# A change to a kernel

A Trainium2 kernel in raw Bass. Each change is traced through the code before it is run; then its result is given, and at the end why.

## The inputs

The reference program's inputs, by name, type and shape:

~~~text
x: float32 [16, 64, 128]
ctx_1024: float32 [16, 64, 128]
mask_BxS2_ik0: int32 [16, 64]
L0_xattn_w_q: float32 [128, 128]
L0_xattn_w_kv: float32 [128, 256]
L0_xattn_w_proj: float32 [128, 128]
L0_xattn_b_proj: float32 [128]
L0_xattn_g_x: float32 [128]
L0_xattn_b_x: float32 [128]
L0_xattn_g_kv: float32 [128]
L0_xattn_b_kv: float32 [128]
L0_ffn_Wq: float32 [16, 128, 64]
L0_ffn_Wk: float32 [16, 128, 64]
L0_ffn_Wv: float32 [16, 8, 128, 64]
L0_ffn_Wo: float32 [16, 8, 64, 128]
L0_ffn_Wsel_v: float32 [16, 8, 128]
L0_ffn_Wsel_o: float32 [16, 8, 128]
L0_ffn_ln1_g: float32 [128]
L0_ffn_ln1_b: float32 [128]
L0_ffn_ln2_g: float32 [128]
L0_ffn_ln2_b: float32 [128]
L0_ffn_W1: float32 [128, 512]
L0_ffn_b1: float32 [512]
L0_ffn_W2: float32 [512, 128]
L0_ffn_b2: float32 [128]
~~~

## The kernel

This version passes the check below. Parts that the changes do not touch are left out, as marked.

~~~python
from contextlib import ExitStack
import numpy as np
import concourse.bass as bass
from concourse import mybir
F32 = mybir.dt.float32
F32R = mybir.dt.float32r
BF16 = mybir.dt.bfloat16
I32 = mybir.dt.int32
ALU = mybir.AluOpType
ACT = mybir.ActivationFunctionType
AX_X = mybir.AxisListType.X
P = 128
BATCH, SEQ, DIM = 16, 64, 128
TILES = BATCH * SEQ // P
XH, XD = 16, 8
H, HD, E = 16, 64, 8
HP = H // 2
NROT, HALF_ROT = 32, 16
FF = 512
HALVES, HTOK = 2, 512
HT = HTOK // P
QUARTERS, QTOK = 4, 256
QT = QTOK // P
QUADS = H // 4
SPLITS = 3
RING = 6
EPS = 1e-5
FILL = 1e9
C_ID, C_BLK, C_COS, C_SIN, C_RANK, C_END = 0, 128, 132, 164, 196, 204
C_COLS, C_ROWS = C_END, C_END + 16
C_ALL = C_ROWS + 3 * DIM
def constants():
    c = np.zeros((P, C_END), np.float32)
    c[:, C_ID:C_ID + P] = np.eye(P)
    own = np.arange(P)[:, None] // XD % 4 == np.arange(4)[None]
# ... lines 36 to 44 left out
    for pair in range(2):
        for e in range(E):
            for half in range(2):
                rows = (row // 32 == 2 * pair + half) & (row % 32 < 8 * SPLITS) & (row % 8 == e)
# ... lines 49 to 51 left out
    for _ in range(SPLITS):
        part = (fill.view(np.uint32) & 0xFFFF0000).view(np.float32)
# ... lines 54 to 59 left out
    def __init__(self, sem, per, first=0):
        self.sem, self.per, self.first = sem, per, first
    def at(self, i, k=None):
        return i * self.per + (self.per if k is None else k) + self.first
class QuarterCount:
    def __init__(self, shared, last, per):
        self.shared, self.last, self.per = shared, last, per
    def of(self, n):
        return self.last if n == QUARTERS - 1 else self.shared
    def at(self, n, k=None):
        before = 0 if n == QUARTERS - 1 else n * self.per
        return self.of(n), before + (self.per if k is None else k)
# ... lines 72 to 75 left out
def layout(inputs, const):
# ... lines 77 to 79 left out
    ff = {n: a["L0_ffn_" + n] for n in ("Wq", "Wk", "Wv", "Wo", "Wsel_v", "Wsel_o", "W1", "W2", "b1")}
# ... lines 81 to 84 left out
    rows = [np.broadcast_to(a["L0_" + n], (P, DIM)) for n in ("xattn_b_proj", "ffn_ln2_g", "ffn_ln2_b")]
# ... lines 86 to 96 left out
def build(nc, x, ctx_in, mask, w_x, Wq, Wk, Wv, Wo, Wsel, W1, W2, const_params, const_sel, const_fill, const_idb,
          out):
    st = ExitStack()
    with st:
        def sb(name, shape, dt=F32):
            return st.enter_context(nc.sbuf_tensor(name, shape, dt))
        def sem(name, per=1, first=0):
            return Count(st.enter_context(nc.semaphore(name)), per, first)
        def quarter_sem(name, per=1):
            shared, last = (st.enter_context(nc.semaphore(name + end)) for end in ("", "_last"))
# ... lines 107 to 109 left out
        ident = cst[:, C_ID:C_ID + P]
# ... lines 111 to 125 left out
        rows = params[:, C_ROWS:C_ROWS + 3 * DIM].rearrange("p (a d) -> p a d", a=3)
# ... lines 127 to 130 left out
        x_all = sb("x_all", [P, TILES, DIM])
        c_all = sb("c_all", [P, TILES, DIM])
        src_all, x2_all = c_all, x_all
# ... lines 134 to 149 left out
        x_att = sb("x_att", [P, XH, SEQ])
# ... lines 151 to 178 left out
        gy = sb("gy", [P, 4, E, HD])
        f_rc = sb("f_rc", [P, H])
        tail_bn = sb("tail_bn", [P, 2, QUARTERS, QT, 6])
        tail_mv = sb("tail_mv", [P, 2, QUARTERS, QT, 2])
        tail_ve = sb("tail_ve", [P, 2, QUARTERS, 2, QT])
        with ExitStack() as phase_1:
            def sb_1(name, shape, dt=F32):
                return phase_1.enter_context(nc.sbuf_tensor(name, shape, dt))
# ... lines 187 to 195 left out
        g_hi = sb("g_hi", [P, 4, HTOK], F32R)
        g_lo = sb("g_lo", [P, 4, HTOK], F32R)
# ... lines 198 to 204 left out
        ps = st.enter_context(nc.psum_tensor("ps", [P, 8, 512], F32))
        Y = [ps[:, 0, :], ps[:, 1, :]]
        A = ps[:, 2:4, :].rearrange("p a b -> p (a b)")
        T = ps[:, 4:6, :].rearrange("p a b -> p (a b)")
        X = ps[:, 6:8, :].rearrange("p a b -> p (a b)")
# ... lines 210 to 213 left out
        beside_room = Room(
# ... lines 215 to 218 left out
            v=v[:, :, HD - XD - 1:HD], p=p_f, mx=f_mx, att=att, rc=f_rc,
            X=ps[:, 0:2, :].rearrange("p a b -> p (a b)"), X0=ps[:, 0, :], X1=ps[:, 1, :])
# ... lines 221 to 223 left out
        def go_part(k):
            return go3[:, :, :, k, :]
        def proj(half):
# ... lines 227 to 232 stand in the diff
            return ps[:, 3 if i == TILES - 1 else 4, 0:2 * P].bitcast(BF16)
        def at_room(j):
            return beside_room if isinstance(j, int) and j == 1 else room
        loads = {n: sem("ld_" + n) for n in
                 ["sel", "x", "ctx", "mask", "vec", "xw", "qk", "wsel", "ff", "idb"]}
        ld_wv = [sem(f"ld_wv{k}") for k in range(H // 2)]
        ld_wo = [sem(f"ld_wo{k}") for k in range(HP)]
# ... lines 240 to 247 left out
        xs_ot, xs_otc, xs_pj, xs_x2 = sem("xs_ot"), sem("xs_otc"), sem("xs_pj"), sem("xs_x2")
        xs_b, xs_keep = sem("xs_b"), sem("xs_keep")
        fs_bn, fs_mv, fs_r, fs_src = sem("fs_bn"), sem("fs_mv"), sem("fs_r", 4), sem("fs_src")
# ... lines 251 to 254 left out
        f_go, f_gt, f_got, f_rot = sem("f_go", 5), sem("f_gt"), sem("f_got"), sem("f_rot", 4)
        f_raq, f_rak = sem("f_raq", 2), sem("f_rak", 2)
        f_qt, f_kt, f_qb, f_kb = sem("f_qt"), sem("f_kt"), sem("f_qb"), sem("f_kb")
        f_s, f_m, f_e = sem("f_s"), sem("f_m"), sem("f_e")
# ... lines 259 to 264 stand in the diff
        PER_PAIR = E - DIRECT
        SPLIT_STEPS = HP * PER_PAIR
        LATE = 2
        VEC_LOADS, FF_LOADS = 2, 2
        p_res, p_bc, p_gm, p_main = sem("p_res"), sem("p_bc", STEPS), sem("p_gm", STEPS), sem("p_main", STEPS)
# ... lines 270 to 277 stand in the diff
                    if s - TAIL_SHIFT * n == t:
                        tail(n, k)
        def late_tails(steps, tail):
            for k in range(steps):
                tail(QUARTERS - 2, k)
                tail(QUARTERS - 1, k)
# ... lines 284 to 286 left out
        def direct(s):
            return step(s)[2] < DIRECT
        def splits(s):
            return sum(not direct(t) for t in range(s + 1))
        t_acc, t_rt, t_bn, t_mv = [quarter_sem(*a) for a in (("t_acc",), ("t_rt",), ("t_bn", QT), ("t_mv", QT))]
        t_half = quarter_sem("t_half")
        t_r, t_z, t_zt, t_y1 = [quarter_sem(*a) for a in (("t_r", 2), ("t_z", QT), ("t_zt",), ("t_y1",))]
        t_h, t_relu, t_o = [quarter_sem(*a) for a in (("t_h", 4), ("t_relu", 4), ("t_o",))]
        t_z2, t_z2t, u_bn = [quarter_sem(*a) for a in (("t_z2",), ("t_z2t",), ("u_bn", QT))]
        u_mv, u_r, u_g = [quarter_sem(*a) for a in (("u_mv", QT), ("u_r", 2), ("u_g", QT))]
        u_out, u_st, u_x2 = quarter_sem("u_out", QT), quarter_sem("u_st", 16), sem("u_x2")
        block = st.enter_context(nc.Block())
        def first(i):
            return isinstance(i, int) and i == 0
# ... lines 301 to 314 stand in the diff
        att_flat, qT_flat = att[:, :, :].rearrange("p h s -> p (h s)"), q_T[:].rearrange("p k s -> p (k s)")
        wide_q, wide_k = [w[:].rearrange("p h n -> p (h n)") for w in (Wq_sb, Wk_sb)]
        r1T, y1T, z2T = att_flat[:, 0:HTOK], att_flat[:, HTOK:2 * HTOK], qT_flat[:, 0:HTOK]
        hT = [w[:, HTOK * k:HTOK * k + HTOK] for w in (wide_q, wide_k) for k in range(2)]
        z_t = x_p[:, 0:8, :].rearrange("p h s -> p (h s)")
        z2_t = x_qd[:].rearrange("p b a h s -> p (b a h s)").rearrange("p (t d) -> p t d", t=HT)
        @block.sync
        def _(sp):
            sp.dma_start(x_all[:], x).then_inc(loads["x"].sem, 16)
            sp.dma_start(c_all[:], ctx_in).then_inc(loads["ctx"].sem, 16)
            sp.dma_start(params[:], const_params).then_inc(loads["vec"].sem, 16)
            sp.dma_start(fill_row[:], const_fill).then_inc(loads["vec"].sem, 16)
            sp.dma_start(xw[:], w_x).then_inc(loads["xw"].sem, 16)
# ... lines 328 to 337 left out
            sp.dma_start(W1_sb, W1).then_inc(loads["ff"].sem, 16)
            sp.dma_start(W2_sb, W2).then_inc(loads["ff"].sem, 16)
# ... lines 340 to 349 left out
        def _(pe):
# ... lines 351 to 362 left out
            def x_scores(j, half):
# ... lines 364 to 368 left out
                def eight_heads(g0, g1):
                    for k in range(4):
                        pair, b = k // 2, k % 2
                        for g in (g0, g1):
                            at = SEQ * (2 * (2 * g + pair) + b)
                            mm = pe.matmul(r.X[:, at:at + SEQ],
# ... lines 375 to 388 left out
            def x_ptrans(j):
                r = at_room(j)
                pe.wait_ge(xs_e.sem, xs_e.at(j))
                for k in range(8):
                    mm = pe.transpose(r.X[:, P * k:P * k + P], r.p[:, 2 * k:2 * k + 2, :].rearrange(
                        "p h s -> p (h s)"), ident)
                mm.then_inc(xs_pt.sem, 1)
            def x_values(j, half):
# ... lines 397 to 399 left out
                for k in range(XH // 2 * half, XH // 2 * (half + 1)):
                    for b in range(2):
                        h = (k + XH // 2 * b) % XH
                        rows = slice(SEQ * b, SEQ * b + SEQ)
                        mm = pe.matmul(x_o_bank(r, h)[rows, (XD + 1) * (h % 8):(XD + 1) * (h % 8 + 1)],
# ... lines 405 to 415 left out
            def g_transpose(g):
                pe.wait_ge(fs_src.sem, fs_src.at(g))
                pe.transpose(X1[:, 3 * P:4 * P], src_all[:, g, :], ident).then_inc(g_tp.sem, 1)
# ... lines 419 to 421 left out
            def f_project(i, half):
                w, dst, done = ((Wq_sb, T, f_q), (Wk_sb, A, f_k))[half]
                pe.wait_ge(g_srcT.sem, g_srcT.at(i))
                if i > 0 and half == 0:
                    pe.wait_ge(f_att.sem, f_att.at(i, 0))
                if i > 0 and half == 1:
                    pe.wait_ge(f_e.sem, f_e.at(i, 0))
                for c in range(2):
# ... lines 430 to 435 stand in the diff
                if h >= 2:
                    pe.wait_ge(f_vg.sem, f_vg.at(i, h - 1))
                if h == 0:
                    pe.wait_ge(f_low.sem, f_low.at(i))
                    if first(i):
                        pe.wait_ge(xs_x2.sem, xs_x2.at(1))
# ... lines 442 to 447 left out
            def f_turn(i, half, dst, done):
                added = (f_raq, f_rak)[half]
                pe.wait_ge(added.sem, added.at(i))
                for k in range(8):
                    mm = pe.transpose(dst[:, P * k:P * k + P],
# ... lines 453 to 463 left out
            def f_scores(i, half):
# ... lines 465 to 467 left out
                for n in range(HP * half, HP * (half + 1)):
                    for a in range(2):
                        k, b = (n + HP * a) % H // 2, n % 2
                        rows, at = slice(HD * a, HD * a + HD), SEQ * (2 * k + b)
                        mm = pe.matmul(A[rows, at:at + SEQ], q_T[rows, k, SEQ * b:SEQ * b + SEQ],
# ... lines 473 to 475 left out
            def f_ptrans(i):
# ... lines 477 to 479 left out
                for k in range(8):
                    mm = pe.transpose(T[:, P * k:P * k + P], p_f[:, 2 * k:2 * k + 2, :].rearrange(
                        "p h s -> p (h s)"), ident)
                mm.then_inc(f_pt.sem, 1)
            def d_gtrans(i):
# ... lines 485 to 487 left out
                if i == TILES - 1:
                    pe.wait_ge(f_otev.sem, f_otev.at(i))
                for q in range(QUADS):
                    mm = pe.transpose(gt_bank(i)[:, P * q:P * q + P], go3[:, q].rearrange("p h s e -> p (h s e)"),
                                      identb[:])
                mm.then_inc(f_gt.sem, 1)
# ... lines 494 to 500 stand in the diff
                    if half == 1:
                        pe.wait_ge(f_pvh.sem, f_pvh.at(i, bank + 1))
                    for k in range(4 * bank, 4 * bank + 4):
                        for b in range(2):
                            a, rows = (b + half) % 2, slice(SEQ * b, SEQ * b + SEQ)
                            at = P * (k % 4) + SEQ * b
                            mm = pe.matmul(oT_banks(i)[HD * a:HD * a + HD, bank, at:at + SEQ],
                                           v[rows, 2 * k + a, :], att[rows, 2 * k + a, :], start=True, stop=True)
                    if half == 0:
                        mm.then_inc(f_pvh.sem, 1)
                if half == 1:
# ... lines 512 to 524 stand in the diff
                f_value(i, 0)
                f_value(i, 1)
                if i > 0:
# ... lines 528 to 565 left out
                    x_values(x, 0)
                    x_values(x, 1)
                f_value(i, 14)
# ... lines 569 to 574 stand in the diff
            pe.wait_ge(loads["vec"].sem, 16 * VEC_LOADS)
            pe.wait_ge(loads["xw"].sem, 16)
            x_transpose(0)
# ... lines 578 to 591 left out
            pe.wait_ge(loads["wsel"].sem, 16)
            g_logits(0)
            pe.wait_ge(loads["qk"].sem, 32)
# ... lines 595 to 600 left out
            pe.wait_ge(loads["idb"].sem, 16)
            tile(0, None, 1, 2)
            for i in range(1, TILES - 2):
                tile(i, i - 1, i + 1, i + 2)
# ... lines 605 to 613 stand in the diff
                              goT_all[rows, quad, hf * HTOK:(hf + 1) * HTOK], start=True,
                              stop=True).then_inc(p_bc.sem, 1)
            def by_head(hf, w, moving, first_pass=False, last_pass=False):
                for a in range(2):
                    rows = slice(HD * a, HD * a + HD)
                    mm = pe.matmul(acc[hf][a], w[rows], moving[rows], start=first_pass and a == 1, stop=last_pass,
                                   skip_group_check=True)
                return mm
            def main(hf, s):
                quad, pair, e = step(s)
# ... lines 624 to 630 stand in the diff
                    pe.wait_ge(p_hi.sem, p_hi.at(hf, q + 1))
                    by_head(hf, lo, g_hi[:, q % 4, :])
                    by_head(hf, hi, g_hi[:, q % 4, :]).then_inc(p_main.sem, 1)
            def low(hf, s):
                q = splits(s) - 1
                quad, pair, e = step(s)
# ... lines 637 to 660 stand in the diff
                    mm = pe.transpose(tail_banks(n)[0][:, P * t:P * t + P], src[:, P * t:P * t + P], ident)
                mm.then_inc(done.of(n), 1)
            def tail_rows(n):
# ... lines 664 to 669 stand in the diff
                turn_back(z_t[:, columns(n)], t_z, n, t_zt)
            def tail_last(n):
                turn_back(z2T[:, columns(n)], t_z2, n, t_z2t)
            def tail_hidden(n, k):
                if k == 0:
                    pe.wait_ge(*t_y1.at(n))
                if n < QUARTERS - 2 and k >= 1:
                    pe.wait_ge(*t_relu.at(n, k))
                if n >= QUARTERS - 2 and k >= 2:
                    pe.wait_ge(*t_relu.at(n, k - 1))
                pe.matmul(tail_banks(n)[1][k % 2], W1_sb[:, P * k:P * k + P], y1T[:, columns(n)], start=True,
                          stop=True).then_inc(t_h.of(n), 1)
            def tail_second(n, k):
                pe.wait_ge(*t_relu.at(n, k + 1))
                mm = pe.matmul(tail_banks(n)[0], W2_sb[:, k, :], hT[k][:, columns(n)], start=(k == 0), stop=(k == 3))
                if k == 3:
                    mm.then_inc(t_o.of(n), 1)
            def tail(n, k):
                if k == 0:
                    tail_rows(n)
                elif k == 1:
                    tail_columns(n)
                elif k < 6:
                    tail_hidden(n, k - 2)
                elif k < 10:
                    tail_second(n, k - 6)
# ... lines 696 to 719 stand in the diff
            def x_norm(j):
                r = at_room(j)
# ... lines 722 to 726 left out
            def x_exp(j):
                r = at_room(j)
                act.wait_ge(xs_mx.sem, xs_mx.at(j))
                for h in range(XH):
                    e = act.activation(r.p[:, h, :], r.X[:, SEQ * h:SEQ * h + SEQ], ACT.Exp, bias=r.mx[:, h:h + 1])
# ... lines 732 to 814 left out
            def round_wo(k):
                act.wait_ge(ld_wo[k].sem, 16)
                act.activation(wo_part[0][:, k, DIRECT:E, :], wo_now[:, k, DIRECT:E, :], ACT.Copy).then_inc(
                    wo_rounded.sem, 1)
# ... lines 819 to 897 left out
            round_wo(2)
            round_wo(3)
            def experts(hf, beside):
                for s in range(STEPS):
                    if not direct(s):
                        q = splits(s) - 1
# ... lines 904 to 910 stand in the diff
                act.activation(y1T[:, columns(n)], tail_banks(n)[0], ACT.Identity, bias=COL["ln1_b"],
                               scale=COL["ln1_g"]).then_inc(t_y1.of(n), 1)
            def tail_relu(n, k):
                act.wait_ge(*t_h.at(n, k + 1))
                act.activation(hT[k][:, columns(n)], tail_banks(n)[1][k % 2], ACT.Relu,
                               bias=b1_sb[:, k:k + 1]).then_inc(t_relu.of(n), 1)
            def tail(n, k):
                if k == 0:
                    tail_gain(n)
# ... lines 920 to 935 stand in the diff
            late_tails(5, tail)
        @block.vector
        def _(dve):
            def x_stats(lo, hi):
                for j in range(lo, hi):
                    dve.bn_stats(x_bn[:, 0, j, :], x_all[:, j, :]).then_inc(xs_bn.sem, 1)
# ... lines 942 to 946 left out
            def x_bias(j):
                if not first(j):
# ... lines 949 to 992 left out
                def at(step):
                    turn = start <= step < end
                    if turn and step >= 3:
                        dve.wait_ge(g_top.sem, g_top.at(g, step - 2))
                    return turn
# ... lines 998 to 1018 left out
            def f_rope(i, half):
                a = slice(H * half, H * half + H)
                part = proj(half)[:, :, 0:NROT]
                dve.wait_ge(f_qkev.sem, f_qkev.at(i, half + 1))
                dve.tensor_tensor(rot_s[:, a, :], part, sin_t.unsqueeze(1).broadcast_to([P, H, NROT]),
                                  ALU.mult).then_inc(f_rot.sem, 1)
                dve.tensor_tensor((part, rot_ck)[half], part, cos_t.unsqueeze(1).broadcast_to([P, H, NROT]),
                                  ALU.mult).then_inc(f_rot.sem, 1)
            def f_rot_q(i):
                h, part = HALF_ROT, proj(0)[:, :, 0:NROT]
                dve.wait_ge(f_rot.sem, f_rot.at(i, 2))
                dve.tensor_tensor(qk[:, 0:H, 0:h], part[:, :, 0:h], rot_s[:, 0:H, h:2 * h], ALU.add).then_inc(f_raq.sem, 1)
                dve.tensor_tensor(qk[:, 0:H, h:2 * h], part[:, :, h:2 * h], rot_s[:, 0:H, 0:h],
                                  ALU.add).then_inc(f_raq.sem, 1)
            def f_gate_value(i, h):
# ... lines 1034 to 1048 stand in the diff
            def d_divide(i):
                dve.wait_ge(f_sm.sem, f_sm.at(i))
                dve.reciprocal(f_rc[:].rearrange("p (k a) -> p a k", a=2), ps[:, 2:4, 0:HP]).then_inc(f_rcs.sem, 1)
                dve.wait_ge(f_rcs.sem, f_rcs.at(i))
                dve.tensor_tensor(go_n[:], gate[:, i % 2, 1], f_rc[:].unsqueeze(2).broadcast_to([P, H, E]),
                                  ALU.mult).then_inc(f_go.sem, 1)
            def d_go_rest(i):
                dve.wait_ge(f_go.sem, f_go.at(i, 2))
                dve.tensor_tensor(go_quads, go_quads, go_part(0), ALU.subtract).then_inc(f_go.sem, 1)
            def d_go_low(i):
                dve.wait_ge(f_go.sem, f_go.at(i, 4))
                dve.tensor_tensor(go_part(2), go_quads, go_part(1), ALU.subtract).then_inc(f_go.sem, 1)
            def tile(i, d, g, x):
                if d is not None:
                    d_sum(d)
# ... lines 1064 to 1112 left out
                if g is not None:
                    g_top2(g, 10, 11)
                f_gate_value(i, 14)
# ... lines 1116 to 1122 stand in the diff
                    x_bias(x)
            def wv_low(k):
                dve.wait_ge(wv_rounded.sem, k + 1)
                dve.tensor_tensor(wv_lo[:, 2 * k:2 * k + 2, :], wv_raw[:, 2 * k:2 * k + 2, :],
                                  wv_hi[:, 2 * k:2 * k + 2, :].bitcast(F32), ALU.subtract).then_inc(wv_split_dve.sem, 1)
            dve.wait_ge(loads["x"].sem, 16)
            dve.wait_ge(loads["ctx"].sem, 16)
            x_stats(0, HEAD_TILES)
            dve.wait_ge(loads["mask"].sem, 16)
            dve.tensor_scalar(keep_k[:], mask_k, 0.0, None, ALU.not_equal).then_inc(set_dve.sem, 1)
            dve.tensor_scalar(masked[:], mask_k, 0.0, None, ALU.is_equal).then_inc(set_dve.sem, 1)
            dve.wait_ge(loads["vec"].sem, 16 * VEC_LOADS)
# ... lines 1135 to 1153 left out
            x_end(1)
            tile(0, None, 1, 2)
            for i in range(1, TILES - 2):
# ... lines 1157 to 1166 stand in the diff
                dve.wait_ge(*t_half.at(n))
                dve.tensor_tensor(r1T[:, columns(n)], acc[n // 2][1][:, columns(n)], r1T[:, columns(n)],
                                  ALU.add).then_inc(t_acc.of(n), 1)
            def tail_stats(n, k, ready, bn, mv):
                dve.wait_ge(*ready.at(n))
                for t in range(QT):
                    dve.bn_stats(tail_bn[:, k, n, t, :], tail_banks(n)[0][:, P * t:P * t + P]).then_inc(bn.of(n), 1)
                dve.wait_ge(*bn.at(n))
                for t in range(QT):
                    dve.bn_aggr(tail_mv[:, k, n, t, :], tail_bn[:, k, n, t, :]).then_inc(mv.of(n), 1)
            def tail_center(n):
                dve.wait_ge(*t_mv.at(n))
                dve.wait_ge(*t_r.at(n))
                for t in range(QT):
                    dve.tensor_scalar(z_t[:, columns(n)][:, P * t:P * t + P], tail_banks(n)[0][:, P * t:P * t + P],
                                      tail_mv[:, 0, n, t, 0:1], tail_ve[:, 0, n, 1, t:t + 1],
                                      ALU.subtract, ALU.mult).then_inc(t_z.of(n), 1)
            def tail_second(n):
                dve.wait_ge(*t_o.at(n))
                dve.scalar_tensor_tensor(out=z2T[:, columns(n)], in0=tail_banks(n)[0], scalar=COL["b2"],
                                         in1=y1T[:, columns(n)], op0=ALU.add, op1=ALU.add).then_inc(t_z2.of(n), 1)
            def tail_gain(n):
                dve.wait_ge(*u_mv.at(n))
                for t in range(QT):
                    dve.scalar_tensor_tensor(out=z_t[:, columns(n)][:, P * t:P * t + P],
# ... lines 1192 to 1209 stand in the diff
                elif k == 1:
                    tail_center(n)
                elif k == 2:
                    tail_second(n)
                elif k == 3:
                    tail_stats(n, 1, t_z2t, u_bn, u_mv)
# ... lines 1216 to 1229 stand in the diff
                    if s >= RING and direct(s - RING):
# ... lines 1231 to 1261 stand in the diff
                t = slice(lo, hi)
                var, ve, r = x_mv[:, :, t, 1], x_ve[:, :, t], x_r[:, :, t]
                width = hi - lo
# ... lines 1265 to 1267 left out
                pool.tensor_tensor(ve, var, eps, ALU.add).then_inc(xs_r.sem, 1)
                for k, (dst, a, b, op) in enumerate((
                        (r, ve, power, ALU.pow), (ve[:, 0], var[:, 0], r[:, 0], ALU.mult),
                        (ve[:, 0], ve[:, 0], r[:, 0], ALU.mult), (ve[:, 0], ve[:, 0], eps[:, 0], ALU.add),
                        (ve[:, 0], ve[:, 0], power[:, 0], ALU.pow), (r[:, 0], ve[:, 0], r[:, 0], ALU.mult))):
# ... lines 1273 to 1279 left out
            def f_rstd(j):
# ... lines 1281 to 1286 left out
                pool.tensor_tensor(f_ve[:, 2:3], f_ve[:, 2:3], f_ve[:, 1:2], ALU.mult).then_inc(fs_r.sem, 1)
            def g_gates(g):
                pool.wait_ge(g_top.sem, g_top.at(g))
                pool.tensor_tensor(oh1[:], oh1[:], oh2[:], ALU.add).then_inc(g_gate.sem, 1)
                pool.wait_ge(g_gate.sem, g_gate.at(g, 1))
                if not first(g):
                    pool.wait_ge(f_gate.sem, f_gate.at(g, 0))
                pool.tensor_tensor(gate_next[:].rearrange("p a h e -> p (a h) e"), oh1[:], sg[:],
                                   ALU.mult).then_inc(g_gate.sem, 1)
            def f_rot_k(i):
                h, a = HALF_ROT, slice(H, 2 * H)
                pool.wait_ge(f_rot.sem, f_rot.at(i))
                pool.tensor_tensor(qk[:, a, 0:h], rot_ck[:, :, 0:h], rot_s[:, a, h:2 * h], ALU.add).then_inc(f_rak.sem, 1)
# ... lines 1300 to 1311 stand in the diff
                                   ALU.add).then_inc(f_es.sem, 1)
            def tile(i, d, g, x):
                if g is not None:
# ... lines 1315 to 1349 left out
            def tail_rstd(n, k, mv, r):
                pool.wait_ge(*mv.at(n))
                pool.tensor_tensor(tail_ve[:, k, n, 0, :], tail_mv[:, k, n, :, 1], eps_t[:, 0:QT],
                                   ALU.add).then_inc(r.of(n), 1)
                pool.wait_ge(*r.at(n, 1))
                pool.tensor_tensor(tail_ve[:, k, n, 1, :], tail_ve[:, k, n, 0, :], powers[:, 0:QT],
                                   ALU.pow).then_inc(r.of(n), 1)
            def experts(hf, beside):
                for s in range(STEPS):
                    if not direct(s):
                        q = splits(s) - 1
# ... lines 1361 to 1367 stand in the diff
                if k == 0:
                    tail_rstd(n, 0, t_mv, t_r)
                else:
                    tail_rstd(n, 1, u_mv, u_r)
            experts(0, lambda s: None)
            experts(1, lambda s: early_tails(s, ((0, 4), (1, 27)), tail))
            late_tails(2, tail)
# ... lines 1375 to 1396 left out
~~~

## The check

Each version is built for the chip and then run in the instruction-level simulator with its race detector on. The run must end, and the outputs must be finite and agree with the reference within bounds. A version can fail by a data race, a semaphore race, a deadlock, NaN or inf, wrong values, a read of memory that it has not written, or a refusal by the build. The simulator fills memory that was never written with NaN and refuses most reads of bytes that still belong to an earlier tile.

## Change 1, to the kernel above

~~~diff
--- before.py
+++ after.py
@@ -227,6 +227,8 @@
             return (T, A)[half].rearrange("p (h n) -> p h n", h=H)
         def sum_bank(a):
             return ps[:, 2 + a, 0:HP]
+        def last_sum_bank(a):
+            return ps[:, 3 + a, 0:HP]
         def oT_banks(i):
             return ps[:, 3:5, :] if i == TILES - 1 else ps[:, 4:6, :]
         def gt_bank(i):
@@ -259,6 +261,9 @@
         f_pt, f_att, f_pv, f_rcs = sem("f_pt"), sem("f_att"), sem("f_pv"), sem("f_rcs")
         f_add, f_sm, f_otev, f_pvh = sem("f_add"), sem("f_sm"), sem("f_otev"), sem("f_pvh", 2)
         f_y, f_vg, f_es = sem("f_y", H), sem("f_vg", H), sem("f_es", 3 * H // 2)
+        f_esd = sem("f_esd")
+        SUM_ON_DVE = (5, 7)
+        ON_POOL = [pair for pair in range(HP) if pair not in SUM_ON_DVE]
         STEPS = HP * E
         DIRECT = 3
         ORDER = ((0, 3, 4, 1, 5, 6, 2, 7), (3, 0, 4, 5, 1, 6, 7, 2))
@@ -270,8 +275,14 @@
         wo_rounded, wo_split, p_hi = sem("wo_rounded"), sem("wo_split"), sem("p_hi", SPLIT_STEPS)
         p_lo, p_low = sem("p_lo", SPLIT_STEPS), sem("p_low", SPLIT_STEPS)
         WO_PIECES = H // 2
-        TAIL_SHIFT = 31
+        TAIL_SHIFT = 29
         AHEAD = 4
+        PE_AT = (3, 4, 7, 22, 28)
+        DVE_AT = (1, 9, 14, 17)
+        ACT_AT = (6, 11, 15, 24)
+        ROUND_AT = (9, 16, 26, 34)
+        LOW_AT = (3, 6, 10, 12, 18, 20, 25, 29, 36, 38, 44, 46)
+        BIAS_AT = (50, 52)
         def early_tails(s, at, tail):
             for n in range(2):
                 for k, t in at:
@@ -301,14 +312,14 @@
         out_tok = out.rearrange("(t b) s d -> (b s) t d", b=2)
         wo_part = [w[:, :, :].rearrange("p (a b) n -> p a (b n)", b=2).rearrange("p a (e n) -> p a e n", e=E)
                    for w in (wo_hi, wo_lo)]
-        g_ring = [gy[:, k, :, :].rearrange("p e n -> p (e n)") for k in range(4)]
-        g_ring += [x_att[:, 8 * k:8 * k + 8, :].rearrange("p h s -> p (h s)") for k in range(RING - 4)]
+        g_ring = [x_att[:, 8 * k:8 * k + 8, :].rearrange("p h s -> p (h s)") for k in range(RING - 4)]
+        g_ring += [gy[:, k, :, :].rearrange("p e n -> p (e n)") for k in range(4)]
         wo_now = big_w[:, :, :].rearrange("p (a b) n -> p a (b n)", b=2).rearrange("p a (e n) -> p a e n", e=E)
         LAST_SPLIT = max(s for s in range(STEPS) if not direct(s))
-        acc = [(ps[:, 0, :], ps[:, 5, :]), (ps[:, 3, :], ps[:, 4, :])]
-        BC = [ps[:, 1, :], ps[:, 6, :], ps[:, 7, :], ps[:, 2, :]]
+        acc = [(ps[:, 6, :], ps[:, 7, :]), (ps[:, 3, :], ps[:, 4, :])]
+        BC = [ps[:, 2, :], ps[:, 0, :], ps[:, 1, :], ps[:, 5, :]]
         def tail_banks(n):
-            a, h0, h1 = (1, 6, 7) if n == QUARTERS - 1 else (0, 5, 2) if n == QUARTERS - 2 else (0, 5, 5)
+            a, h0, h1 = (0, 1, 5) if n == QUARTERS - 1 else (6, 7, 2) if n == QUARTERS - 2 else (6, 7, 7)
             return ps[:, a, 0:QTOK], [ps[:, h0, 0:QTOK], ps[:, h1, 0:QTOK]]
         def columns(n):
             return slice(n % 2 * QTOK, (n % 2 + 1) * QTOK)
@@ -430,6 +441,12 @@
                     mm = pe.matmul(dst[:, 512 * c:512 * c + 512], srcT[:, i % 2],
                                    w[:, 8 * c:8 * c + 8, :].rearrange("p h s -> p (h s)"), start=True, stop=True)
                 mm.then_inc(done.sem, 1)
+            def residual(hf):
+                if hf == 0:
+                    pe.wait_ge(xs_x2.sem, xs_x2.at(TILES - 1))
+                for t in range(HT):
+                    pe.matmul(acc[hf][0][:, P * t:P * t + P], src_all[:, HT * hf + t, :], ident, start=(t == 0),
+                              stop=False, skip_group_check=True)
             def f_value(i, h):
                 if h < 2 and not first(i):
                     pe.wait_ge(f_vg.sem, f_vg.at(i, h - 1))
@@ -494,7 +511,11 @@
             def d_values(i, half):
                 if half == 0:
                     pe.wait_ge(f_att.sem, f_att.at(i))
-                    pe.wait_ge(f_es.sem, f_es.at(i))
+                    if i == TILES - 1:
+                        pe.wait_ge(f_es.sem, f_es.at(i, 3 * len(ON_POOL)))
+                        pe.wait_ge(f_esd.sem, len(SUM_ON_DVE))
+                    else:
+                        pe.wait_ge(f_es.sem, f_es.at(i))
                     if not (isinstance(i, int) and i == TILES - 1):
                         pe.wait_ge(f_raq.sem, f_raq.at(i + 1))
                 for bank in range(2):
@@ -512,13 +533,16 @@
                     mm.then_inc(f_pv.sem, 1)
             def d_sums(i):
                 pe.wait_ge(f_add.sem, f_add.at(i))
+                if i == TILES - 1:
+                    pe.wait_ge(f_otev.sem, f_otev.at(i))
                 if not (isinstance(i, int) and i == TILES - 1):
                     pe.wait_ge(f_rot.sem, f_rot.at(i + 1))
                 by_batch = f_sum[:, :].rearrange("p (k b) -> p b k", b=2)
                 for a in range(2):
                     own = slice(HD * a, HD * a + HD)
                     for b in range(2):
-                        mm = pe.matmul(sum_bank(a)[SEQ * b:SEQ * b + SEQ, :], ident[own, own], by_batch[own, b, :],
+                        bank = last_sum_bank(a) if i == TILES - 1 else sum_bank(a)
+                        mm = pe.matmul(bank[SEQ * b:SEQ * b + SEQ, :], ident[own, own], by_batch[own, b, :],
                                        start=True, stop=True)
                 mm.then_inc(f_sm.sem, 1)
             def tile(i, d, g, x):
@@ -569,6 +593,8 @@
                 if x is not None:
                     x_otrans(x)
                 f_value(i, 15)
+                if i == TILES - 1:
+                    residual(0)
                 f_ptrans(i)
                 if x is not None:
                     x_out(x)
@@ -605,9 +631,15 @@
             tile(TILES - 2, TILES - 3, TILES - 1, None)
             tile(TILES - 1, TILES - 2, None, None)
             def spread_two(hf, s):
+                if hf == 1 and s < 4:
+                    pe.wait_ge(p_gm.sem, p_gm.at(0, STEPS + s - 2))
                 if s >= 4:
                     pe.wait_ge(p_gm.sem, p_gm.at(hf, s - 2))
                 for k in (s, s + 1):
+                    if hf == 0 and k in (1, 2):
+                        pe.wait_ge(f_vg.sem, f_vg.at(TILES - 1, H - 2 + k))
+                    if hf == 0 and k == 3:
+                        pe.wait_ge(f_att.sem, f_att.at(TILES - 1))
                     quad, pair, e = step(k)
                     rows = slice(HD * pair, HD * pair + HD)
                     pe.matmul(BC[k % 4], sel[rows, pair * E + e, :],
@@ -624,7 +656,7 @@
                 hp = 2 * quad + pair
                 if direct(s):
                     pe.wait_ge(p_gm.sem, p_gm.at(hf, s + 1))
-                    by_head(hf, wo_now[:, hp, e, :], g_ring[s % RING], s == 0).then_inc(p_main.sem, 1)
+                    by_head(hf, wo_now[:, hp, e, :], g_ring[(STEPS * hf + s) % RING], s == 0).then_inc(p_main.sem, 1)
                 else:
                     q = splits(s) - 1
                     hi, lo = [w[:, hp, e, :] for w in wo_part]
@@ -637,24 +669,22 @@
                 pe.wait_ge(p_lo.sem, p_lo.at(hf, q + 1))
                 by_head(hf, wo_part[0][:, 2 * quad + pair, e, :], g_lo[:, q % 4, :],
                         last_pass=(s == LAST_SPLIT)).then_inc(p_low.sem, 1)
-            def experts(hf, beside):
-                pe.wait_ge(p_res.sem, p_res.at(hf))
-                for t in range(HT):
-                    pe.matmul(acc[hf][0][:, P * t:P * t + P], z2_t[:, t, :], ident, start=(t == 0), stop=False,
-                              skip_group_check=True)
-                for s in range(0, AHEAD, 2):
-                    spread_two(hf, s)
-                for s in range(STEPS + LATE):
-                    if s % 2 == 0 and s + AHEAD < STEPS:
-                        spread_two(hf, s + AHEAD)
-                    if s < STEPS:
-                        if hf == 0 and s % (2 * E) == 0:
-                            pe.wait_ge(wo_split.sem, 2 * (s // (2 * E)) + 2)
-                        main(hf, s)
-                    if s >= LATE and not direct(s - LATE):
-                        low(hf, s - LATE)
-                    if s < STEPS:
-                        beside(s)
+            def experts(beside):
+                for t in range(2 * STEPS + LATE):
+                    ahead, s, late = t + AHEAD, t % STEPS, t - LATE
+                    if t % 2 == 0 and ahead < 2 * STEPS:
+                        if ahead == STEPS:
+                            pe.wait_ge(f_otev.sem, f_otev.at(last))
+                            pe.wait_ge(f_got.sem, f_got.at(last))
+                        spread_two(ahead // STEPS, ahead % STEPS)
+                    if t < 2 * STEPS:
+                        if t < STEPS and s % (2 * E) == 0:
+                            pe.wait_ge(wo_split.sem, 4 * (s // (2 * E)) + 4)
+                        main(t // STEPS, s)
+                    if late >= 0 and not direct(late % STEPS):
+                        low(late // STEPS, late % STEPS)
+                    if t < 2 * STEPS:
+                        beside(t // STEPS, s)
             def turn_back(src, ready, n, done):
                 pe.wait_ge(*ready.at(n))
                 for t in range(QT):
@@ -664,6 +694,7 @@
                 if n > 0:
                     pe.wait_ge(*u_g.at(n - 1 if n < QUARTERS - 1 else n - 2))
                 if n == 0:
+                    pe.wait_ge(loads["ff"].sem, 16 * FF_LOADS)
                     pe.wait_ge(*t_acc.at(1))
                 turn_back(r1T[:, columns(n)], t_acc, n, t_rt)
             def tail_columns(n):
@@ -696,24 +727,27 @@
                 else:
                     tail_last(n)
             def first_half(s):
-                if s == 0:
+                if s == PE_AT[0]:
                     d_values(last, 0)
-                if s == 1:
+                if s == PE_AT[1]:
                     d_values(last, 1)
-                if s == 12:
+                if s == PE_AT[2]:
+                    d_sums(last)
+                if s == PE_AT[3]:
                     d_gtrans(last)
+                if s == PE_AT[4]:
+                    pe.wait_ge(f_got.sem, f_got.at(last))
+                    residual(1)
+            def second_half(s):
+                early_tails(s, (
+                    (0, 4), (1, 8), (2, 13), (3, 15), (6, 16), (4, 17), (7, 18), (5, 19), (8, 20), (9, 21), (10, 25)), tail)
             last = TILES - 1
             pe.wait_ge(f_got.sem, f_got.at(last - 1))
             pe.wait_ge(loads["sel"].sem, 16)
-            d_sums(last)
-            pe.wait_ge(f_att.sem, f_att.at(last))
-            pe.wait_ge(f_rcs.sem, f_rcs.at(last))
-            experts(0, first_half)
+            spread_two(0, 0)
+            spread_two(0, 2)
+            experts(lambda hf, s: second_half(s) if hf else first_half(s))
             pe.wait_ge(loads["ff"].sem, 16 * FF_LOADS)
-            pe.wait_ge(f_otev.sem, f_otev.at(last))
-            pe.wait_ge(f_got.sem, f_got.at(last))
-            experts(1, lambda s: early_tails(s, (
-                (0, 1), (1, 7), (2, 14), (3, 16), (6, 17), (4, 18), (7, 19), (5, 20), (8, 21), (9, 22), (10, 25)), tail))
             late_tails(11, tail)
         @block.scalar
         def _(act):
@@ -904,7 +938,7 @@
                         act.wait_ge(p_gm.sem, p_gm.at(hf, s + 1))
                         if hf == 1 or q >= 4:
                             act.wait_ge(p_low.sem, p_low.at(hf, q - 3))
-                        act.activation(g_hi[:, q % 4, :], g_ring[s % RING], ACT.Copy).then_inc(p_hi.sem, 1)
+                        act.activation(g_hi[:, q % 4, :], g_ring[(STEPS * hf + s) % RING], ACT.Copy).then_inc(p_hi.sem, 1)
                     beside(s)
             def tail_gain(n):
                 act.wait_ge(*t_zt.at(n))
@@ -920,16 +954,16 @@
                 else:
                     tail_relu(n, k - 1)
             def first_half(s):
-                if s == 2:
+                if s == ACT_AT[0]:
                     d_ot_copy(TILES - 1)
-                if s == 5:
+                if s == ACT_AT[1]:
                     d_go_hi(TILES - 1)
-                if s == 8:
+                if s == ACT_AT[2]:
                     d_go_mid(TILES - 1)
-                if s == 15:
+                if s == ACT_AT[3]:
                     d_gt_copy(TILES - 1)
-                if s in (8, 16, 21, 28):
-                    round_wo(4 + (8, 16, 21, 28).index(s))
+                if s in ROUND_AT:
+                    round_wo(4 + ROUND_AT.index(s))
             experts(0, first_half)
             act.wait_ge(loads["ff"].sem, 16 * FF_LOADS)
             experts(1, lambda s: early_tails(s, ((0, 13), (1, 16), (2, 18), (3, 20), (4, 22)), tail))
@@ -1034,15 +1068,31 @@
                 if h == 0:
                     dve.wait_ge(f_gate.sem, f_gate.at(i))
                 dve.wait_ge(f_y.sem, f_y.at(i, h + 1))
-                if h % 2 == 0 and (h >= 4 or not first(i)):
+                if i == TILES - 1 and h % 2 == 0 and h >= 4:
+                    old = h // 2 - 2
+                    if old in SUM_ON_DVE:
+                        dve.wait_ge(f_esd.sem, SUM_ON_DVE.index(old) + 1)
+                    else:
+                        dve.wait_ge(f_es.sem, f_es.at(i, 3 * ON_POOL.index(old) + 3))
+                elif h % 2 == 0 and (h >= 4 or not first(i)):
                     dve.wait_ge(f_es.sem, f_es.at(i, 3 * (h // 2 - 1)))
                 dve.tensor_tensor(gy[:, h % 4], Y[h % 2].rearrange("p (e n) -> p e n", e=E),
                                   gate[:, i % 2, 0, h, :].unsqueeze(2).broadcast_to([P, E, HD]),
                                   ALU.mult).then_inc(f_vg.sem, 1)
+                if i == TILES - 1 and h % 2 == 1 and h // 2 in SUM_ON_DVE:
+                    dve.wait_ge(f_vg.sem, f_vg.at(i, h + 1))
+                    dve.tensor_reduce(v[:, h - 1:h + 1, 0:HD],
+                                      gy[:, h % 4 - 1:h % 4 + 1, :, :].rearrange("p k e n -> p k n e"), AX_X,
+                                      ALU.add).then_inc(f_esd.sem, 1)
             def f_soft(i):
                 dve.wait_ge(f_s.sem, f_s.at(i))
                 s = A.rearrange("p (h s) -> p h s", h=H)
                 dve.tensor_reduce(f_mx[:], s, AX_X, ALU.max, negate=True).then_inc(f_m.sem, 1)
+            def wo_low(k, part):
+                own = slice(DIRECT, DIRECT + 3) if part == 0 else slice(DIRECT + 3, E)
+                dve.wait_ge(wo_rounded.sem, k + 1)
+                dve.tensor_tensor(wo_part[1][:, k, own, :], wo_now[:, k, own, :],
+                                  wo_part[0][:, k, own, :].bitcast(F32), ALU.subtract).then_inc(wo_split.sem, 1)
             def d_sum(i):
                 dve.wait_ge(f_e.sem, f_e.at(i))
                 dve.tensor_reduce(f_sum[:], p_f[:], AX_X, ALU.add).then_inc(f_add.sem, 1)
@@ -1116,7 +1166,13 @@
                 if g is not None:
                     g_top2(g, 11, 12)
                     f_low_part(g)
+                if i == TILES - 1:
+                    wo_low(0, 0)
+                    wo_low(0, 1)
                 f_gate_value(i, 15)
+                if i == TILES - 1:
+                    wo_low(1, 0)
+                    wo_low(1, 1)
                 if g is not None:
                     g_top2(g, 12, 13)
                 if x is not None:
@@ -1157,10 +1213,6 @@
                 tile(i, i - 1, i + 1, i + 2)
             tile(TILES - 2, TILES - 3, TILES - 1, None)
             tile(TILES - 1, TILES - 2, None, None)
-            def wo_low(k):
-                dve.wait_ge(wo_rounded.sem, k + 1)
-                dve.tensor_tensor(wo_part[1][:, k, DIRECT:E, :], wo_now[:, k, DIRECT:E, :],
-                                  wo_part[0][:, k, DIRECT:E, :].bitcast(F32), ALU.subtract).then_inc(wo_split.sem, 1)
             def tail_take(n):
                 dve.wait_ge(p_low.sem, p_low.at(n // 2))
                 dve.tensor_copy(r1T[:, columns(n)], acc[n // 2][0][:, columns(n)]).then_inc(t_half.of(n), 1)
@@ -1192,18 +1244,18 @@
                                              in0=tail_banks(n)[0][:, P * t:P * t + P],
                                              scalar=tail_mv[:, 1, n, t, 0:1], in1=rows[:, 1, :], op0=ALU.subtract,
                                              op1=ALU.mult).then_inc(u_g.of(n), 1)
-            def tail_end(n):
+            def tail_end(n, t):
+                if n == 0 and t == 0:
+                    dve.wait_ge(u_x2.sem, 2)
                 dve.wait_ge(*u_g.at(n))
                 dve.wait_ge(*u_r.at(n))
-                for t in range(QT):
-                    dve.scalar_tensor_tensor(out=x_all[:, n * QT + t, :], in0=z_t[:, columns(n)][:, P * t:P * t + P],
-                                             scalar=tail_ve[:, 1, n, 1, t:t + 1], in1=x2_all[:, n * QT + t, :],
-                                             op0=ALU.mult, op1=ALU.add).then_inc(u_out.of(n), 1)
-            def tail_bias():
-                dve.wait_ge(loads["ff"].sem, 16 * FF_LOADS)
-                dve.tensor_tensor(x2_all[:], x2_all[:], rows[:, 2, :].unsqueeze(1).broadcast_to([P, TILES, DIM]),
+                dve.scalar_tensor_tensor(out=x_all[:, n * QT + t, :], in0=z_t[:, columns(n)][:, P * t:P * t + P],
+                                         scalar=tail_ve[:, 1, n, 1, t:t + 1], in1=x2_all[:, n * QT + t, :],
+                                         op0=ALU.mult, op1=ALU.add).then_inc(u_out.of(n), 1)
+            def tail_bias(half):
+                own = slice(HT * half, HT * half + HT)
+                dve.tensor_tensor(x2_all[:, own], x2_all[:, own], rows[:, 2, :].unsqueeze(1).broadcast_to([P, HT, DIM]),
                                   ALU.add).then_inc(u_x2.sem, 1)
-                dve.wait_ge(u_x2.sem, 1)
             def tail(n, k):
                 if k == 0:
                     tail_stats(n, 0, t_rt, t_bn, t_mv)
@@ -1216,14 +1268,27 @@
                 elif k == 4:
                     tail_gain(n)
                 else:
-                    tail_end(n)
+                    tail_end(n, k - 5)
             def first_half(s):
-                if s == 6:
+                if s == DVE_AT[0]:
+                    d_sum(TILES - 1)
+                if s == DVE_AT[1]:
+                    d_divide(TILES - 1)
+                if s == DVE_AT[2]:
                     d_go_rest(TILES - 1)
-                if s == 9:
+                if s == DVE_AT[3]:
                     d_go_low(TILES - 1)
-                if s in (2, 11, 17, 22, 29, 37):
-                    wo_low(2 + (2, 11, 17, 22, 29, 37).index(s))
+                if s in LOW_AT:
+                    n = LOW_AT.index(s)
+                    wo_low(2 + n // 2, n % 2)
+                if s in BIAS_AT:
+                    tail_bias(BIAS_AT.index(s))
+            def second_half(s):
+                if s == 1:
+                    tail_take(0)
+                if s == 3:
+                    tail_take(1)
+                early_tails(s, ((0, 7), (1, 10), (2, 25), (3, 29), (4, 30), (5, 32), (6, 34)), tail)
             def experts(hf, beside):
                 for s in range(STEPS):
                     dve.wait_ge(p_bc.sem, p_bc.at(hf, s + 1))
@@ -1231,31 +1296,22 @@
                         dve.wait_ge(p_main.sem, p_main.at(hf, s - RING + 1))
                     if s >= RING and not direct(s - RING):
                         dve.wait_ge(p_lo.sem, p_lo.at(hf, splits(s - RING)))
-                    if s < RING and hf == 1:
-                        dve.wait_ge(p_main.sem, p_main.at(0))
-                        dve.wait_ge(p_lo.sem, p_lo.at(0))
+                    if hf == 0 and s in (2, 4):
+                        dve.wait_ge(f_es.sem, f_es.at(TILES - 1, 3 * sum(p <= s // 2 + 5 for p in ON_POOL)))
+                    if s < RING and hf == 1 and direct(STEPS + s - RING):
+                        dve.wait_ge(p_main.sem, p_main.at(0, STEPS + s - RING + 1))
+                    if s < RING and hf == 1 and not direct(STEPS + s - RING):
+                        dve.wait_ge(p_lo.sem, p_lo.at(0, splits(STEPS + s - RING)))
                     quad, pair, e = step(s)
-                    dve.tensor_tensor(g_ring[s % RING], BC[s % 4],
+                    dve.tensor_tensor(g_ring[(STEPS * hf + s) % RING], BC[s % 4],
                                       oT_all[:, 2 * quad + pair, hf * HTOK:(hf + 1) * HTOK],
                                       ALU.mult).then_inc(p_gm.sem, 1)
                     beside(s)
-            d_sum(TILES - 1)
-            for k in range(2):
-                wo_low(k)
-            dve.wait_ge(fs_src.sem, fs_src.at(TILES - 1))
-            dve.wait_ge(xs_keep.sem, xs_keep.at(TILES - 1))
-            dve.tensor_copy(z2_t, src_all[:, 0:HT, :]).then_inc(p_res.sem, 1)
-            d_divide(TILES - 1)
-            dve.wait_ge(f_es.sem, f_es.at(TILES - 1))
             experts(0, first_half)
-            dve.tensor_copy(z2_t, src_all[:, HT:2 * HT, :]).then_inc(p_res.sem, 1)
-            tail_take(0)
-            tail_take(1)
-            tail_bias()
-            experts(1, lambda s: early_tails(s, ((0, 5), (1, 9), (2, 25), (3, 29), (4, 30), (5, 31)), tail))
+            experts(1, second_half)
             tail_take(2)
             tail_take(3)
-            late_tails(6, tail)
+            late_tails(7, tail)
         @block.gpsimd
         def _(pool):
             def x_rstd(n, lo, hi):
@@ -1300,12 +1356,15 @@
                 pool.tensor_tensor(qk[:, a, h:2 * h], rot_ck[:, :, h:2 * h], rot_s[:, a, 0:h],
                                    ALU.add).then_inc(f_rak.sem, 1)
             def f_expert_sum(i, pair):
+                if i == TILES - 1 and pair in SUM_ON_DVE:
+                    return
+                n = ON_POOL.index(pair) if i == TILES - 1 else pair
                 g = gy[:, 2 * (pair % 2):2 * (pair % 2) + 2]
                 pool.wait_ge(f_vg.sem, f_vg.at(i, 2 * pair + 2))
                 pool.tensor_tensor(g[:, :, 0:4, :], g[:, :, 0:4, :], g[:, :, 4:8, :], ALU.add).then_inc(f_es.sem, 1)
-                pool.wait_ge(f_es.sem, f_es.at(i, 3 * pair + 1))
+                pool.wait_ge(f_es.sem, f_es.at(i, 3 * n + 1))
                 pool.tensor_tensor(g[:, :, 0:2, :], g[:, :, 0:2, :], g[:, :, 2:4, :], ALU.add).then_inc(f_es.sem, 1)
-                pool.wait_ge(f_es.sem, f_es.at(i, 3 * pair + 2))
+                pool.wait_ge(f_es.sem, f_es.at(i, 3 * n + 2))
                 if pair == 0 and not first(i):
                     pool.wait_ge(f_pv.sem, f_pv.at(i, 0))
                 pool.tensor_tensor(v[:, 2 * pair:2 * pair + 2, 0:HD], g[:, :, 0, :], g[:, :, 1, :],
@@ -1361,7 +1420,7 @@
                         pool.wait_ge(p_hi.sem, p_hi.at(hf, q + 1))
                         if hf == 1 or q >= 4:
                             pool.wait_ge(p_low.sem, p_low.at(hf, q - 3))
-                        pool.tensor_tensor(g_lo[:, q % 4, :], g_ring[s % RING], g_hi[:, q % 4, :].bitcast(F32),
+                        pool.tensor_tensor(g_lo[:, q % 4, :], g_ring[(STEPS * hf + s) % RING], g_hi[:, q % 4, :].bitcast(F32),
                                            ALU.subtract).then_inc(p_lo.sem, 1)
                     beside(s)
             def tail(n, k):
~~~

### Trace

**Step 1. The hunks in order.**
- Adds `last_sum_bank(a)` = `ps[:, 3 + a, 0:HP]`, banks 3 and 4.
- Adds `f_esd`, `SUM_ON_DVE = (5, 7)`, `ON_POOL` = 0, 1, 2, 3, 4, 6, and the schedule tables.
- `g_ring` puts its two `x_att` slots first. `acc[0]` moves to banks 6, 7; `acc[1]` stays on 3, 4. `BC` becomes banks 2, 0, 1, 5. The tail banks move.
- `residual(hf)` adds `src_all` straight from SBUF into `acc[hf][0]`.
- `d_values` waits for 18 on `f_es` and 2 on `f_esd` in the last tile.
- `d_sums` adds a wait on `f_otev` and uses `last_sum_bank` in the last tile.
- `spread_two` gains waits. The ring index becomes `(STEPS * hf + s) % RING`. `experts` on PE runs both halves in one loop.
- PE calls the last tile's `d_values`, `d_sums`, `d_gtrans` and `residual(1)` at steps 3, 4, 7, 22, 28.
- ACT and DVE calls move. DVE sums two pairs and splits `wo_low` in two. `tail_end` and `tail_bias` are split. The `z2_t` copies are gone.
- Pool skips pairs 5 and 7 in the last tile.

**Step 2. Are the expert sums complete?** Pool does six pairs with three increments each, 18 in all, as `3 * len(ON_POOL)` asks. DVE does pair 5 after h=11 and pair 7 after h=15, so `f_esd` reaches 2. For h=14, `old` is 5, and the wait for 1 is met by the reduce issued after h=11. For h=12, `old` is 4, so `f_es` is waited to 15, which is pair 4's third increment. For h=10, `old` is 3 and the count is 12. The reduce itself waits `f_vg` at h+1, so its input has landed. These counts agree.

**Step 3. Does the first ring trip overwrite `gy`?** Steps 2 to 5 write gy 0 to 3. At s=2, pairs up to 6 in `ON_POOL` number six, giving 18, so pair 6 has left gy 0 and 1. At s=4 the wait is 18 again. Pair 7's reader is a DVE reduce ahead of the write on DVE; at s=4 DVE waits `p_bc` at 5, PE's matmul k=4 that raises it comes after PE's wait for 2 on `p_gm`, and DVE gives that count after the reduce. Across halves, 64 steps leave slot 64 % 6 = 4 for hf=1, s=0. Its previous user is step 58, which is `STEPS + s - RING`, and the added waits name that step. The ring holds.

**Step 4. Are the first `BC` writes ordered?** k=1 goes to bank 0 and waits `f_vg` at 15, so h=14 has been read. k=2 goes to bank 1 and waits for 16. k=3 goes to bank 5, formerly T, and waits `f_att`. k=0 goes to bank 2, formerly A; it comes after the last tile's `f_ptrans`, whose input is the exponentials read from A (that function's waits are left out), and after the wait on `f_got` of tile 6, which follows the division in tile 6. No fault shows here.

**Step 5. Do the Wo pieces arrive?** At s=0 PE asks for 4, met by `wo_low(0, ·)` and `wo_low(1, ·)` in the last tile. At s=16 it asks for 8, met by the calls at 3, 6, 10, 12. At s=32 it asks for 12, met by 18, 20, 25, 29. At s=48 it asks for 16, met by 36, 38, 44, 46. The roundings of pieces 4 to 7 come at ACT steps 9, 16, 26, 34, all ahead of their users. No cycle appears.

**Step 6. Can `d_sums` at PE step 7 complete?** It waits `f_add`, given by `d_sum` at DVE step 1, and `f_otev`, given by ACT step 6. ACT needs `p_gm` for at most step 6, and PE has already spread well past that. The wait on `f_otev` also keeps the sums from overwriting oT in banks 3 and 4 before the copy. So the sums land in columns 0:8 of banks 3 (a=0) and 4 (a=1), and `f_sm` fires.

**Step 7. Who reads those sums?** `d_divide`, called by DVE at s=9, is printed and has no hunk:
`dve.reciprocal(f_rc[:].rearrange("p (k a) -> p a k", a=2), ps[:, 2:4, 0:HP])`.
It has no branch for the last tile and reads banks 2 and 3. Its a=0 values come from bank 2, and its a=1 values from bank 3, which holds the a=0 sums. Bank 4 is not read. Since `BC[0]` is now `ps[:, 2, :]`, bank 2 holds a spread gate.

**Step 8. Is the bank 2 read ordered against PE?** k=8 writes bank 2, and DVE s=8 consumes it. The next write is k=12, issued at t=8 by `spread_two(0, 12)`. Its wait is `p_gm.at(0, 10)`, count 10. DVE reaches 10 with the multiply of s=9, which precedes the `d_divide` call of that step. The division's wait is `f_sm`, incremented by PE at t=7, before `spread_two(0, 12)` on PE's queue. Thus both instructions can start after the s=9 multiply: PE writes all 512 columns of bank 2 while DVE reads columns 0:8. PE's matmul does not wait on `f_rcs`, and the read does not wait for `p_bc` of k=12. The removed lines include `pe.wait_ge(f_rcs.sem, f_rcs.at(last))`, formerly ahead of the expert loop. The Trainium skill's PSUM page calls a TensorE write beside a VectorE read in one bank and quadrant a collision. This suspicion stays open to the end as a real race.

**Step 9. What would the values be without the race?** The spread gates are mostly zero, as routing picks few experts, so the reciprocal may give inf there. Otherwise it is a gate's reciprocal where the sum's was needed. a=1 heads get the a=0 sums. E or F would follow, but the race is on the same instruction.

**Step 10. Remaining places, briefly.** `residual(1)` at s=28 writes bank 3 after `f_got`, so the gt copy has read it. `residual(0)` writes bank 6 after `xs_x2` reaches its full count; the deciding lines on who last writes `src_all` are left out. `tail_end` waits for `u_x2` at 2, met by `BIAS_AT` 50 and 52.

**Step 11. Weighing.** The mismatch between `last_sum_bank` and `d_divide` is certain. Its first visible effect should be the unordered PE write of `BC[0]` in bank 2 against the DVE reciprocal, flagged by the race detector. Inf from reciprocals of zero gates ranks second, plain wrong values third. The forecast is a data race.

Verdict before the run: it fails with a data race (chance of passing: 3 in 100).

### Result

The version failed with a data race.

~~~text
PsumBankConflict: PSUM bank conflict (core 0): DVE READ(ps) and the earlier PE WRITE(ps) both use PSUM bank 2, partitions 0-31, and nothing orders them: the earlier instruction is PE instruction #1767 and engine DVE is only synchronized with PE instructions through #1766.
Prior Instruction I-2281 :  PE Matmult wait:S[p_gm]>=10 out=[dt.float32@ps_set+1024:[[4096, 128], [1, 512]]] in=[dt.bfloat16@goT_all_set:[[4096, 64], [1, 512]], dt.bfloat16@late_w_set+256:[[4096, 64], [1, 128]]] start_tensor_calc=True stop_tensor_calc=True tile_size=(64, 128) tile_position=(0, 0)  update:S[p_bc]++1
Current Instruction I-5215 : DVE Reciprocal wait:S[f_sm]>=8 out=[dt.float32@f_rc_set:[[16, 128], [1, 2], [2, 8]]] in=[dt.float32@ps_set+1024:[[4096, 128], [512, 2], [1, 8]]]  update:S[f_rcs]++1
~~~

## Trying a fix

Steps 7 and 8 found this: PE's write of ps_set+1024, waiting p_gm>=10, is k=12 into BC[0]; the DVE Reciprocal waiting f_sm>=8 reads banks 2 and 3. The repair must make d_divide read where last_sum_bank writes, banks 3 and 4, in the last tile.

~~~diff
--- before.py
+++ after.py
@@ -1099,5 +1099,6 @@
             def d_divide(i):
                 dve.wait_ge(f_sm.sem, f_sm.at(i))
-                dve.reciprocal(f_rc[:].rearrange("p (k a) -> p a k", a=2), ps[:, 2:4, 0:HP]).then_inc(f_rcs.sem, 1)
+                sums = ps[:, 3:5, 0:HP] if i == TILES - 1 else ps[:, 2:4, 0:HP]
+                dve.reciprocal(f_rc[:].rearrange("p (k a) -> p a k", a=2), sums).then_inc(f_rcs.sem, 1)
                 dve.wait_ge(f_rcs.sem, f_rcs.at(i))
                 dve.tensor_tensor(go_n[:], gate[:, i % 2, 1], f_rc[:].unsqueeze(2).broadcast_to([P, H, E]),
~~~

The last division now reads both sums and leaves bank 2 to the gate spreads. f_sm follows PE's writes of banks 3 and 4; d_gtrans likely waits on f_go before it reuses bank 3, and acc[1][1] first takes bank 4 in the second half. No count or space changes. The remaining risk is a hidden fault in the moved tail schedule or in the removed waits, such as xs_keep, whose partner lines are left out. Chance of passing: 82 in 100.

The patched version passed the check.

With the last tile's division on banks 3 and 4 the check finds no race, and the values agree within its bounds. The patch cures the fault: it adds no wait and gives up nothing of the change. That `d_gtrans` waits on `f_go` was a guess at left-out lines. The printed lines order bank 3 anyway: at t=22 `spread_two(0, 26)` waits for 24 on `p_gm`, which DVE reaches only after `d_divide` and its own wait on `f_rcs`. The xs_keep worry did not show in this run. The patched version was not run on a chip. Change 1 leaves the semaphore `p_res` without a printed user; whether a left-out line uses it cannot be seen.

## Why change 1 failed

Two engines' accesses to one PSUM bank and quadrant must be ordered, whatever bytes they touch. The rule comes from the message and from the Trainium skill's page on PSUM, which calls a TensorE write beside a VectorE read a `PSUM_COLLISION`. Before the change the sums and the read agreed on banks 2 and 3, and `pe.wait_ge(f_rcs.sem, f_rcs.at(last))` stood before `experts(0, first_half)`. The change moved the last tile's sums to banks 3 and 4, gave bank 2 to `BC[0]` and removed that wait, but left `d_divide` reading banks 2 and 3.

On a chip. A chip would be harmed (not run): even without overlap the code divides by the wrong data.

The trace in hindsight. Steps 7 and 8 decided it, and the message shows the pair that step 8 named. The result settles step 8's open doubt. It does not show step 9's inf or wrong values (not run). The wrong read itself is certain from the code, and the patched version does not have it. Steps 4 and 10 leaned on left-out lines for the readers of A and the writers of `src_all`.

To carry over. When a change moves a PSUM result to other banks for one tile only, follow every reader of that result for that tile. Where a removed wait ordered a reader against the next user of the bank, check what orders them now.
